# A change to a kernel

A Trainium2 kernel in raw Bass. Each change is traced through the code before it is run; then its result is given, and at the end why.

## The inputs

From the reference program:

~~~python
kernel_name = 'mk_gps_d2_gnn_r16_a4d18e'
~~~

The reference program's inputs, by name, type and shape:

~~~text
x: float32 [3125, 256]
src: int32 [50000]
dst: int32 [50000]
edge_attr_384: float32 [50000, 384]
L0_gnn_Wq: float32 [256, 256]
L0_gnn_bq: float32 [256]
L0_gnn_Wk: float32 [256, 256]
L0_gnn_bk: float32 [256]
L0_gnn_Wv: float32 [256, 256]
L0_gnn_bv: float32 [256]
L0_gnn_Wskip: float32 [256, 256]
L0_gnn_bskip: float32 [256]
L0_gnn_Wgate: float32 [1, 768]
L0_gnn_bgate: float32 [1]
L0_gnn_ln_w: float32 [256]
L0_gnn_ln_b: float32 [256]
L0_gnn_prelu_a: float32 []
L0_mix_Wqkv: float32 [256, 768]
L0_mix_Wproj: float32 [256, 256]
L0_mix_bproj: float32 [256]
L0_mix_ln_g: float32 [256]
L0_mix_ln_b: float32 [256]
L0_mix_Wg1: float32 [256, 64]
L0_mix_bg1: float32 [64]
L0_mix_Wg2: float32 [64, 256]
L0_mix_bg2: float32 [256]
L0_ffn_Wr: float32 [256, 8]
L0_ffn_br: float32 [8]
L0_ffn_W1: float32 [8, 256, 256]
L0_ffn_b1: float32 [8, 256]
L0_ffn_g1: float32 [8, 256]
L0_ffn_be1: float32 [8, 256]
L0_ffn_m1: float32 [8, 256]
L0_ffn_v1: float32 [8, 256]
L0_ffn_W2: float32 [8, 256, 256]
L0_ffn_b2: float32 [8, 256]
L0_ffn_g2: float32 [8, 256]
L0_ffn_be2: float32 [8, 256]
L0_ffn_m2: float32 [8, 256]
L0_ffn_v2: float32 [8, 256]
L0_ffn_Wo: float32 [8, 256, 256]
L0_ffn_bo: float32 [8, 256]
L1_gnn_W_edge: float32 [256, 384]
L1_gnn_b_edge: float32 [256]
L1_gnn_W_node: float32 [256, 256]
L1_gnn_b_node: float32 [256]
L1_gnn_base_weight: float32 [256, 256]
L1_gnn_spline_weight: float32 [256, 256, 7]
L1_gnn_spline_scaler: float32 [256, 256]
L1_mix_w_qkv: float32 [768, 256, 5]
L1_mix_bn_gamma: float32 [768]
L1_mix_bn_beta: float32 [768]
L1_mix_w_dw: float32 [768, 1, 5]
L1_mix_w_pw: float32 [768, 32, 1]
L1_mix_w_res: float32 [256, 512, 1]
L1_mix_b_res: float32 [256]
L1_ffn_W1: float32 [256, 1024]
L1_ffn_b1: float32 [1024]
L1_ffn_Wg: float32 [1024, 8]
L1_ffn_bg: float32 [8]
L1_ffn_Wd: float32 [8, 1024, 256]
L1_ffn_bd: float32 [8, 256]
~~~

## The kernel

This version passes the check below. Parts that the changes do not touch are left out, as marked.

~~~python
from contextlib import ExitStack
import numpy as np
import concourse.bass as bass
from concourse import mybir
from concourse.alu_op_type import AluOpType as ALU
F32 = mybir.dt.float32
I32 = mybir.dt.int32
BF16 = mybir.dt.bfloat16
ACT = mybir.ActivationFunctionType
AX = mybir.AxisListType
P = 128
N = 3125
NT = -(-N // P)
NP = NT * P
F = 256
FT = F // P
U = 5
TU = NT // U
CW = NP // 10
NC = NP // CW
E = 50000
# ... lines 22 to 26 left out
EP = ET * P
# ... lines 28 to 31 left out
HEADS = 4
HD = F // HEADS
# ... lines 34 to 45 left out
MT = MC // P
# ... lines 47 to 49 left out
        self.eng, self.sem, self.n, self.base = eng, sem, 0, 0
# ... lines 51 to 59 left out
class Stage:
# ... lines 61 to 66 left out
    def sb(self, name, shape, dt=F32):
        return self.ctx.enter_context(self.nc.sbuf_tensor(f"{self.name}_{name}", shape, dt))
    def gather_sem(self, name):
        return self.nc.alloc_semaphore(f"{self.name}_{name}")
    def sem(self, name):
        return self.ctx.enter_context(self.nc.semaphore(f"{self.name}_{name}"))
# ... lines 73 to 76 left out
        def _(sp):
            start = used[0]
            for i, n in enumerate(used):
                if i + 1 == len(used) or used[i + 1] != n + 1:
                    sp.sem_clear(range(start, n + 1))
                    start = used[i + 1] if i + 1 < len(used) else None
def tiles_in(tt):
    return [tt * U + u for u in range(U)]
def mean_and_variance(nc, c, stats, mv, work):
    even, odd = stats[:, :, 1], stats[:, :, 4]
    c(nc.vector.tensor_tensor(mv[:, :, 0], even, odd, ALU.add))
    c(nc.vector.tensor_tensor(work[:], even, odd, ALU.subtract))
    c(nc.vector.tensor_scalar(mv[:, :, 0], mv[:, :, 0], 0.5, None, ALU.mult))
    c(nc.vector.scalar_tensor_tensor(work[:], work[:], 0.25, work[:], ALU.mult, ALU.mult))
    c(nc.vector.tensor_tensor(mv[:, :, 1], stats[:, :, 2], stats[:, :, 5], ALU.add))
    c(nc.vector.scalar_tensor_tensor(mv[:, :, 1], mv[:, :, 1], 1.0 / F, work[:], ALU.mult, ALU.add))
    c(nc.vector.tensor_scalar(mv[:, :, 1], mv[:, :, 1], LN_EPS, None, ALU.add))
def layer_norm(nc, name, src, rows, cols, ident, banks, gain=None, shift=None):
    with Stage(nc, name) as st:
        stats = st.sb("stats", [P, NT, 6])
        mv = st.sb("mean_var", [P, NT, 2])
        rstd = st.sb("rstd", [P, NT])
        var_ready, std_ready, rows_ready = st.sem("var"), st.sem("std"), st.sem("rows")
        transposed, copied, own = st.sem("transposed"), st.sem("copied"), st.sem("own")
# ... lines 101 to 119 left out
            def _(pe):
                for tt in range(TU):
                    for u in range(U):
                        pe.wait_ge(rows_ready, tt * U + u + 1)
                        pe.wait_ge(copied, (tt * U + u) * FT + FT)
                        for f in range(FT):
                            nc.tensor.transpose(banks[u][:, f * P:(f + 1) * P],
                                                rows[:, bass.ds(tt * U + u, 1), f * P:(f + 1) * P],
                                                ident[:]).then_inc(transposed, 1)
# ... lines 129 to 148 left out
        rows = st.sb("rows", [P, U, n, F])
        loaded, product, added = st.sem("loaded"), st.sem("product"), st.sem("added")
# ... lines 151 to 170 left out
            def _(pe):
                pe.wait_ge(loaded, 32 * n)
                for tt in range(TU):
                    for u in range(U):
                        for j in range(n):
                            pe.wait_ge(added, (tt * U + u) * n + j + 1)
                            for f in range(FT):
                                mm = nc.tensor.matmul(bank(u * n + j), cols[:, f, bass.ds((tt * U + u) * P, P)],
                                                      w[:, j, f], start=f == 0, stop=f == FT - 1)
                            mm.then_inc(product, 1)
            @block.vector
            def _(dve):
                dve.sem_inc(added, U)
                with dve.Fori(0, TU) as tt:
                    for u in range(U):
                        dve.wait_ge(stored[u], (tt + 1) * (16 * n))
                        for j in range(n):
                            dve.wait_ge(product, (tt * U + u) * n + j + 1)
                            nc.vector.tensor_tensor(rows[:, u, j], bank(u * n + j), b[:, j], ALU.add).then_inc(added, 1)
def constants(nc, a, m, banks):
    R = ET // ROW_TILES
# ... lines 192 to 211 left out
        own, tables, turned, lines, used = (st.sem(x) for x in ("own", "tables", "turned", "lines", "used"))
# ... lines 213 to 216 left out
            def _(sp):
                sp.dma_start(dst_i[:], a["dst_tiles"]).then_inc(edges, 16)
                sp.dma_start(m.src[:], a["src_tiles"]).then_inc(nodes, 16)
                sp.dma_start(m.x[:], a["x"].rearrange("(t p) f -> p t f", p=P)).then_inc(nodes, 16)
                sp.wait_ge(nodes, 32)
# ... lines 222 to 335 left out
        to = st.sb("to", [P, UN, G * P], I32)
# ... lines 337 to 363 left out
            def _(act):
                act.sem_inc(freed, UN)
                with act.Fori(0, rounds_of(act, m)) as r:
                    for u in range(UN):
                        s = act.snap(r * UN + u)
                        t, i = step_at(act, m, s)
                        act.wait_ge(hots, s + 1)
                        act.dma_start(to[:, u], a["dst_line"][0:1, bass.ds(i * P, G * P)].to_broadcast([P, G * P])).then_inc(arrived[u], 16)
                        act.wait_ge(freed, s + 1)
                        nc.scalar.activation(ix[:, u * G:(u + 1) * G], m.src[:, bass.ds(i, G)], ACT.Copy).then_inc(index, 1)
            @block.gpsimd
            def _(pool):
                with pool.Fori(0, rounds_of(pool, m)) as r:
                    for u in range(UN):
                        pool.wait_ge(index, r * UN + (u + 1))
                        pool.wait_ge(stored[u], r * 16 + 16)
                        pool.sem_inc(gathers, 1)
                        for g in range(u * G, (u + 1) * G):
                            nc.gpsimd.indirect_dma_start(
                                out=qv[:, u, g - u * G, :], out_offset=None, in_=m.d_qv,
                                in_offset=bass.IndirectOffsetOnAxis(ap=ix[:, g:g + 1], axis=0)
                            ).then_inc(gathered[g], 16)
# ... lines 386 to 440 left out
def largest_scores(nc, a, m, banks):
    TR = ROW_TILES
    R = ET // TR
    ROW = TR * P
    with Stage(nc, "largest") as st:
        dst = st.sb("dst", [R, 3, ROW], I32)
        S = st.sb("S", [R, HEADS, ROW])
        wide = st.sb("V", [P, HEADS, ROW])
        V = wide[0:R]
        W = st.sb("W", [R, HEADS, ROW])
        bound = st.sb("bound", [R, 2, ROW])
        down = st.sb("down", [R, ROW])
# ... lines 453 to 458 left out
        loaded, own, rows, scans, turned, done, backs, kept = (
            st.sem(x) for x in ("loaded", "own", "rows", "scans", "turned", "done", "backs", "kept"))
        with nc.Block() as block:
            @block.sync
            def _(sp):
                for j, x in enumerate(("dst_scan", "before_scan", "after_scan")):
                    sp.dma_start(dst[:, j], a[x]).then_inc(loaded, 16)
                sp.wait_ge(loaded, 48)
# ... lines 467 to 488 left out
            def _(act):
                for b in range(TR):
                    act.wait_ge(backs, b + 1)
                    nc.scalar.activation(m.probs[:].rearrange("p (r b) h -> p b r h", b=TR)[:, b],
                                         banks[b][:, 0:HEADS * R].rearrange("p (h r) -> p r h", h=HEADS), ACT.Copy)
# ... lines 494 to 533 left out
def unordered_scores(nc, a, m, st, S, wide):
    R, _, ROW = S.shape
    node_of = st.sb("node_of", [P, NT])
    to = st.sb("to", [P, ROW], I32)
    mask = st.sb("mask", [P, 2, ROW])
    row = st.sb("row", [P, HEADS, ROW])
# ... lines 540 to 544 left out
    named, kept, arrived, used, maxed, stored, own, indexed, taken, gathers = (
        st.sem(x) for x in ("named", "rows_kept", "arrived", "used", "maxed", "stored", "own2", "indexed", "taken", "gathers"))
# ... lines 547 to 608 left out
def attention_sums(nc, a, m, banks):
    WIDE = F + HEADS
    with Stage(nc, "attend") as st:
# ... lines 612 to 616 left out
        weighted, multiplied, kept, hots, copied, own = (
            st.sem(x) for x in ("weighted", "multiplied", "kept", "hots", "copied", "own"))
        diff, exps, free = st.sem("diff"), st.sem("exps"), st.sem("free")
# ... lines 620 to 622 left out
            def _(sp):
                with sp.Fori(0, rounds_of(sp, m)) as r:
                    for u in range(UN):
                        t, i = step_at(sp, m, r * UN + u)
                        sp.wait_ge(weighted, r * UN + (u + 1))
                        sp.sem_inc(free, 1)
                        sp.dma_start(v[:, u], m.d_v[u][:, bass.ds(i, G), :]).then_inc(arrived[u], 16)
# ... lines 630 to 661 left out
            def _(pool):
                pool.sem_inc(hots, UN)
                pool.sem_inc(weighted, UN)
                pool.sem_inc(kept, UN)
                pool.wait_ge(exps, 1)
                with pool.Fori(0, rounds_of(pool, m)) as r:
                    for u in range(UN):
                        s = pool.snap(r * UN + u)
                        t, i = step_at(pool, m, s)
                        pool.wait_ge(multiplied, s + 1)
                        nc.gpsimd.tensor_copy(pv[:, u, :, F:WIDE], m.probs[:, bass.ds(i, G), :]).then_inc(copied, 1)
# ... lines 673 to 726 left out
def linear_attention(nc, a, m, banks):
    B = 32
    with Stage(nc, "context") as st:
# ... lines 730 to 736 left out
        loaded, product, copied, shift, exps, own = (st.sem(x) for x in ("loaded", "product", "copied", "shift", "exps", "own"))
        turned, v_made, ek_copied, v_copied, done = (st.sem(x) for x in ("turned", "v_made", "ek_copied", "v_copied", "done"))
        with nc.Block() as block:
            @block.sync
            def _(sp):
                sp.dma_start(wk[:], a["mix_wk"]).then_inc(loaded, 16)
                sp.dma_start(wv[:], a["mix_wv"]).then_inc(loaded, 16)
                sp.wait_ge(loaded, 32)
            @block.tensor
            def _(pe):
# ... lines 747 to 757 left out
                def front(t, u):
                    pe.wait_ge(ek_copied, t + 1)
                    for c in range(FT):
                        tr = nc.tensor.transpose(banks[u][:, c * P:(c + 1) * P], kT[:, c, bass.ds(t * P, P)], m.ident[:])
# ... lines 762 to 784 left out
            def _(act):
                act.sem_inc(copied, FT)
                with act.Fori(0, NC) as i:
                    for c in range(FT):
                        act.wait_ge(product, i * FT + c + 1)
                        nc.scalar.activation(kT[:, c, bass.ds(i * CW, CW)], banks[c][:, 0:CW], ACT.Copy).then_inc(copied, 1)
                act.wait_ge(shift, FT)
                for c in range(FT):
                    nc.scalar.activation(kT[:, c, 0:N], kT[:, c, 0:N], ACT.Exp, bias=top[:, c:c + 1],
                                         accum_out=total[:, c:c + 1]).then_inc(exps, 1)
                act.sem_inc(ek_copied, 2)
                with act.Fori(0, NT // 2) as half:
                    t = half * 2
                    for u in range(2):
                        act.wait_ge(turned, t + u + 1)
                        act.wait_ge(done, t + u + 1)
                        nc.scalar.activation(ek[:, u], banks[u][:, 0:F], ACT.Copy).then_inc(ek_copied, 1)
                act.wait_ge(turned, NT)
                act.wait_ge(done, NT)
                nc.scalar.activation(ek[:, 0], banks[0][:, 0:F], ACT.Copy).then_inc(ek_copied, 1)
            @block.vector
            def _(dve):
# ... lines 807 to 810 left out
                dve.wait_ge(copied, FT * NC + FT)
                for c in range(FT):
                    nc.vector.tensor_reduce(top[:, c:c + 1], kT[:, c, 0:N], AX.X, ALU.max, negate=True).then_inc(shift, 1)
# ... lines 814 to 823 left out
                c_(nc.vector.reciprocal(total[:], total[:]))
# ... lines 825 to 829 left out
def gated_mix(nc, a, m, banks):
    GH = F // 4
    with Stage(nc, "mix") as st:
# ... lines 833 to 839 left out
        gate = st.sb("gate", [P, FT, CW])
        loaded, hid, gelu, product, sig, qc, mixed = (st.sem(x) for x in ("loaded", "hid", "gelu", "product", "sig", "qc", "mixed"))
        with nc.Block() as block:
            @block.sync
            def _(sp):
                for to, x in ((wq, "mix_wq"), (wg1, "mix_wg1"), (wg2, "mix_wg2"), (bg1, "mix_bg1"), (bg2, "mix_bg2")):
                    sp.dma_start(to[:], a[x]).then_inc(loaded, 16)
                sp.wait_ge(loaded, 80)
            @block.tensor
            def _(pe):
                pe.wait_ge(loaded, 80)
                with pe.Fori(0, NC // 2) as ii:
                    for u in range(2):
                        pe.wait_ge(gelu, ii * 2 + u + 1)
                        for f in range(FT):
                            mm = nc.tensor.matmul(banks[u][0:GH, 0:CW], wg1[:, f], m.big[:, f, bass.ds((ii * 2 + u) * CW, CW)],
                                                  start=f == 0, stop=f == FT - 1)
                        mm.then_inc(hid, 1)
                with pe.Fori(0, NC) as i:
                    for c in range(FT):
                        pe.wait_ge(qc, i * FT + c + 1)
                        for f in range(FT):
                            mm = nc.tensor.matmul(banks[2 + c][:, 0:CW], wq[:, f, c * P:(c + 1) * P],
                                                  m.xT[:, f, bass.ds(i * CW, CW)], start=f == 0, stop=f == FT - 1)
# ... lines 864 to 869 left out
                    for c in range(FT):
                        pe.wait_ge(qc, i * FT + c + 1 + FT)
                        pe.wait_ge(mixed, i * FT + c + 1)
                        nc.tensor.matmul(banks[6 + c][:, 0:CW], m.context[:, c], qT[:, c], start=True, stop=True).then_inc(product, 1)
            @block.scalar
            def _(act):
# ... lines 876 to 883 left out
                with act.Fori(0, NC) as i:
                    for c in range(FT):
                        act.wait_ge(product, i * 6 + 3 + c)
                        act.wait_ge(mixed, i * FT + c + 1)
                        nc.scalar.activation(gate[:, c], banks[4 + c][:, 0:CW], ACT.Sigmoid, bias=bg2[:, c:c + 1]).then_inc(sig, 1)
            @block.vector
            def _(dve):
                dve.sem_inc(qc, FT)
                dve.sem_inc(mixed, FT)
                with dve.Fori(0, NC) as i:
                    for c in range(FT):
                        dve.wait_ge(product, i * 6 + 1 + c)
                        dve.wait_ge(mixed, i * FT + c + 1)
                        nc.vector.tensor_copy(qT[:, c], banks[2 + c][:, 0:CW]).then_inc(qc, 1)
                    for c in range(FT):
                        dve.wait_ge(product, i * 6 + 5 + c)
                        dve.wait_ge(sig, i * FT + c + 1 + FT)
# ... lines 901 to 1023 stand in the diff
    act_exp()
    c(nc.vector.tensor_reduce(total[:], w[:], AX.X, ALU.add))
    c(nc.vector.reciprocal(total[:], total[:]))
    c(nc.vector.tensor_tensor(w[:], w[:], total[:].unsqueeze(2).to_broadcast(list(w.shape)), ALU.mult))
def soft_experts(nc, a, m, banks):
    CH = 2 * CW
    with Stage(nc, "soft") as st:
        wr = st.sb("wr", [P, FT, XQ])
        br = st.sb("br", [P, XQ])
        bo = st.sb("bo", [XQ, F])
        z = st.sb("z", [P, NT, XQ])
        w = st.sb("w", [P, NT, XQ])
        top = st.sb("top", [P, NT])
        total = st.sb("total", [P, NT])
        wT = st.sb("wT", [XQ, NP])
# ... lines 1039 to 1041 left out
        W = st.sb("W", [P, 2, 3, FT, F])
        h1 = st.sb("h1", [P, FT, CH])
        h2 = st.sb("h2", [P, FT, CH])
        loaded, own, logits, zs, exps, std, scales, wts, turned, wcopy = (
            st.sem(x) for x in ("loaded", "own", "logits", "zs", "exps", "std", "scales", "wts", "turned", "wcopy"))
# ... lines 1047 to 1050 left out
        with nc.Block() as block:
            @block.sync
            def _(sp):
# ... lines 1054 to 1059 left out
                with sp.Fori(0, XQ // 2) as ee:
                    for j in range(2):
                        sp.wait_ge(w_used, ee * 2 + j + 1)
                        for k, x in enumerate(("ffn_w1", "ffn_w2", "ffn_wo")):
                            sp.dma_start(W[:, j, k], a[x][bass.ds(ee * 2 + j, 1)].rearrange("e p f n -> p (e f) n")).then_inc(wload[j], 16)
            @block.gpsimd
            def _(pool):
                pool.sem_inc(w_used, 2)
                nc.gpsimd.memset(m.sums[:], 0.0)
            @block.tensor
            def _(pe):
                pe.wait_ge(loaded, 80)
                for t in range(NT):
                    for f in range(FT):
                        mm = nc.tensor.matmul(banks[0][:, t * XQ:(t + 1) * XQ], m.xT[:, f, t * P:(t + 1) * P], wr[:, f],
# ... lines 1075 to 1077 left out
                for tt in range(TU):
                    for u in range(U):
                        pe.wait_ge(wcopy, tt * U + u + 1)
                        nc.tensor.matmul(banks[4 + u % 2][0:XQ, 0:P], w[:, bass.ds(tt * U + u, 1), :].rearrange("p t e -> p (t e)"),
                                         m.ident[:], start=True, stop=True).then_inc(turned, 1)
# ... lines 1083 to 1087 left out
                with pe.Fori(0, XQ // 2) as ee:
                    for j in range(2):
                        pe.wait_ge(wload[j], ee * 48 + 48)
                        pe.sem_inc(begun, 1)
                        with pe.Fori(0, TU) as ch:
                            n = (ee * 2 + j) * TU + ch
                            for layer, (src, dst) in enumerate(((m.xT, h1), (h1, h2))):
                                for hf in range(2):
                                    for c in range(FT):
# ... lines 1097 to 1100 left out
                                        for f in range(FT):
                                            cols = m.xT[:, f, bass.ds(ch * CH + hf * CW, CW)] if layer == 0 else h1[:, f, hf * CW:(hf + 1) * CW]
# ... lines 1103 to 1112 left out
                        pe.wait_ge(outs, (ee * 2 + j) * (TU * U) + TU * U)
                        pe.sem_inc(w_used, 1)
            @block.scalar
            def _(act):
                act.sem_inc(relu, HSLOTS)
                act.wait_ge(std, 1)
                nc.scalar.activation(sc[:], sc[:], ACT.Sqrt).then_inc(std, 1)
# ... lines 1120 to 1122 left out
                with act.Fori(0, TU) as tt:
                    for u in range(U):
                        act.wait_ge(turned, tt * (2 * U) + 2 * u + 1)
                        nc.scalar.activation(wT[:, bass.ds((tt * U + u) * P, P)], banks[4 + u % 2][0:XQ, 0:P], ACT.Copy).then_inc(wcopy, 1)
                act.wait_ge(scales, 1)
                with act.Fori(0, XQ) as e:
                    with act.Fori(0, TU) as ch:
                        n = e * TU + ch
                        for layer, dst in enumerate((h1, h2)):
                            for hf in range(2):
                                for c in range(FT):
# ... lines 1134 to 1136 left out
                                    nc.scalar.activation(dst[:, c, hf * CW:(hf + 1) * CW], banks[k % HSLOTS][:, 0:CW], ACT.Relu,
                                                         scale=sc[:, layer, bass.ds(e, 1), c], bias=bi[:, layer, bass.ds(e, 1), c]).then_inc(relu, 1)
            @block.vector
            def _(dve):
# ... lines 1141 to 1145 left out
                nc.vector.tensor_scalar(scv, raw[:, :, 4], BN_EPS, None, ALU.add).then_inc(std, 1)
# ... lines 1147 to 1173 left out
def edge_convolution(nc, a, m, banks):
    with Stage(nc, "conv") as st:
# ... lines 1176 to 1183 left out
        loaded, index, made, ready, multiplied, kept, biased = (
            st.sem(x) for x in ("w", "index", "made", "ready", "multiplied", "kept", "biased"))
        gathers, free = st.sem("gathers"), st.sem("free")
# ... lines 1187 to 1192 left out
            def _(sp):
                sp.dma_start(w[:], a["gnn1_wedge"]).then_inc(loaded, 16)
                sp.dma_start(b[:], a["gnn1_bedge"]).then_inc(loaded, 16)
                with sp.Fori(0, rounds_of(sp, m)) as r:
                    for u in range(UN):
                        t, i = step_at(sp, m, r * UN + u)
                        sp.wait_ge(made, r * UN + (u + 1))
                        sp.sem_inc(free, 1)
                        sp.dma_start(eT[:, u], a["edges"][:, bass.ds(i, G)]).then_inc(arrived[u], 16)
            @block.scalar
            def _(act):
                with act.Fori(0, rounds_of(act, m)) as r:
                    for u in range(UN):
                        t, i = step_at(act, m, r * UN + u)
                        act.wait_ge(ready, r * UN + (u + 1))
                        nc.scalar.activation(ix[:, u * G:(u + 1) * G], m.src[:, bass.ds(i, G)], ACT.Copy).then_inc(index, 1)
            @block.gpsimd
            def _(pool):
                with pool.Fori(0, rounds_of(pool, m)) as r:
                    for u in range(UN):
                        pool.wait_ge(index, r * UN + (u + 1))
                        pool.sem_inc(gathers, 1)
                        for g in range(G):
                            nc.gpsimd.indirect_dma_start(
                                out=h[:, u, g, :], out_offset=None, in_=m.d_h,
                                in_offset=bass.IndirectOffsetOnAxis(ap=ix[:, u * G + g:u * G + g + 1], axis=0)
                            ).then_inc(gathered[u * G + g], 16)
# ... lines 1220 to 1287 left out
def spline_layer(nc, a, m, banks):
    SETS = 3
    assert NT % SETS == 1
    with Stage(nc, "spline") as st:
# ... lines 1292 to 1300 left out
        loaded, turned, copied, own, own_act, parts, bases, made, added, knots = (
            st.sem(x) for x in ("loaded", "turned", "copied", "own", "own_act", "parts", "bases", "made", "added", "knots"))
        with nc.Block() as block:
            @block.sync
            def _(sp):
                for to, x in ((wb, "base_w"), (ws, "spline_w"), (scaler, "spline_scaler")):
                    sp.dma_start(to[:], a[x]).then_inc(loaded, 16)
                sp.wait_ge(loaded, 48)
            @block.tensor
            def _(pe):
                pe.wait_ge(loaded, 48)
                pe.sem_inc(made, SETS)
                def turn(t, u):
                    pe.wait_ge(copied, t + 1)
                    for f in range(FT):
                        tr = nc.tensor.transpose(banks[u][:, f * P:(f + 1) * P], m.sums[:, bass.ds(t, 1), f * P:(f + 1) * P], m.ident[:])
# ... lines 1317 to 1387 left out
def ball_attention(nc, a, m, banks):
# ... lines 1389 to 1392 left out
    with Stage(nc, "ball") as st:
# ... lines 1394 to 1403 left out
        junk = st.sb("junk", [P, 2, 3, 512])
        junk2 = st.sb("junk2", [P, 512])
        stats = st.sb("stats", [P, MT, NC, 6])
        mv = st.sb("mv", [P, MT, 2])
# ... lines 1408 to 1416 left out
        loaded, own, own_act = st.sem("loaded"), st.sem("own"), st.sem("own_act")
# ... lines 1418 to 1422 left out
        nsq, nroot, orot, ocopy, resed, ftd, tanh = (st.sem(x) for x in ("nsq", "nroot", "orot", "ocopy", "resed", "ftd", "tanh"))
        with nc.Block() as block:
            @block.sync
            def _(sp):
                for to, x in ((w[:], "ball_w"), (gb[:], "ball_bn"), (wdw[:], "ball_wdw"), (mix[:, :, 1], "ball_wpw"),
                              (wres[:], "ball_wres"), (bres[:], "ball_bres")):
                    sp.dma_start(to, a[x]).then_inc(loaded, 16)
                sp.wait_ge(loaded, 16 * 6)
            @block.scalar
            def _(act):
                with act.Fori(0, TU) as tt:
                    for t in tiles_in(tt):
                        nc.scalar.activation(out[:, bass.ds(t, 1), 0:F].rearrange("p t f -> p (t f)"),
                                             m.rows[:, bass.ds(t, 1), :].rearrange("p t f -> p (t f)"), ACT.Square,
                                             accum_out=norm[:, bass.ds(t, 1)]).then_inc(sq_done, 1)
# ... lines 1438 to 1499 left out
            def _(dve):
# ... lines 1501 to 1547 left out
                def body(t, u):
# ... lines 1549 to 1561 left out
                    for b in range(3):
                        to = z[:, u].rearrange("p (h k n) -> p h k n", h=2, k=MT)[:, :, 2 * b:2 * b + 2]
# ... lines 1564 to 1612 left out
            def _(pe):
                pe.wait_ge(loaded, 96)
                pe.sem_inc(tcopied, 1)
                for tt in range(TU):
                    for u in range(U):
                        pe.wait_ge(scaled, tt * U + u + 1)
                        pe.wait_ge(tcopied, tt * U + u + 1)
                        for f in range(FT):
                            tr = nc.tensor.transpose(banks[u][:, f * P:(f + 1) * P], m.rows[:, bass.ds(tt * U + u, 1), f * P:(f + 1) * P], m.ident[:])
# ... lines 1622 to 1658 left out
                def turn(t, u):
                    pe.wait_ge(ocopy, t + 1)
                    for k in range(OT):
                        tr = nc.tensor.transpose(banks[u][:, k * P:(k + 1) * P],
# ... lines 1663 to 1677 left out
def top_expert(nc, a, m, banks):
# ... lines 1679 to 1684 left out
    with Stage(nc, "top") as st:
# ... lines 1686 to 1695 left out
        before = st.sb("before", [P, P])
        ones = st.sb("ones", [P, P])
# ... lines 1698 to 1709 left out
        loaded, own, hid, gelu, logits, z_kept, zs, exps, chosen, counted, placed, zeroed, made = (
            st.sem(x) for x in ("loaded", "own", "hid", "gelu", "logits", "z_kept", "zs", "exps", "chosen", "counted",
                                "placed", "zeroed", "made"))
# ... lines 1713 to 1716 left out
            def _(sp):
                for to, x in ((w1, "top_w1"), (b1, "top_b1"), (wg, "top_wg"), (bg, "top_bg"), (bd, "top_bd")):
                    sp.dma_start(to[:], a[x]).then_inc(loaded, 16)
                for e in range(XQ):
                    sp.dma_start(wd[:, e], a["top_wd"][e]).then_inc(experts, 16)
                for j in range(0, SLOTS, 2):
                    sp.dma_start(sorted_rows[j * P:(j + 2) * P, :].rearrange("(j p) f -> p j f", p=P),
                                 m.zeros[:].rearrange("p (j f) -> p j f", j=2)).then_inc(zeroed, 16)
                sp.wait_ge(zeroed, 16 * (SLOTS // 2))
                sp.wait_ge(experts, 16 * XQ)
# ... lines 1727 to 1830 left out
        turned, copied, hid2, gelu2, y_made, y_kept, stored, added, own2 = (
# ... lines 1832 to 1835 left out
        with nc.Block() as block:
            @block.sync
            def _(sp):
# ... lines 1839 to 1850 left out
                for t in range(0, NT - 1, U):
                    n = min(U, NT - 1 - t)
                    sp.wait_ge(added, t + n)
                    sp.dma_start(m.out[t * P:(t + n) * P, :].rearrange("(t p) f -> p t f", p=P), m.x[:, t:t + n, :]).then_inc(stored, 16)
                sp.wait_ge(added, NT)
# ... lines 1856 to 1858 left out
            def _(pe):
                pe.sem_inc(y_made, 1)
                with pe.Fori(0, QUADS // 2) as qq:
                    for u in range(2):
                        q = qq * 2 + u
                        pe.wait_ge(arrived[u], (qq + 1) * 16)
                        pe.wait_ge(copied, q * FT + FT)
                        for f in range(FT):
                            for j in range(QT):
                                tr = nc.tensor.transpose(banks[f][:, j * P:(j + 1) * P], xs[:, u, j, f * P:(f + 1) * P], m.ident[:])
                        tr.then_inc(turned, 1)
                        pe.wait_ge(copied, q * FT + 2 * FT)
# ... lines 1871 to 1886 left out
            def _(act):
                act.sem_inc(copied, FT)
                act.sem_inc(gelu2, 2)
                with act.Fori(0, QUADS // 2) as qq:
                    for u in range(2):
# ... lines 1892 to 1894 left out
                        for f in range(FT):
                            nc.scalar.activation(xsT[:, f], banks[f][:, 0:QW], ACT.Copy).then_inc(copied, 1)
# ... lines 1897 to 1901 left out
            def _(pool):
                for u in range(2):
                    pool.wait_ge(y_stored[u], 16 + 16 * (QUADS // 2))
                for t in range(NT):
                    if t >= RING:
                        pool.wait_ge(added, t - RING + 1)
                    nc.gpsimd.indirect_dma_start(
                        out=yx[:, t % RING, :], out_offset=None, in_=sorted_out,
                        in_offset=bass.IndirectOffsetOnAxis(ap=slot[:, t:t + 1], axis=0)).then_inc(gathered[t % RING], 16)
            @block.vector
            def _(dve):
                dve.sem_inc(y_kept, 4)
                dve.sem_inc(hid2, 1)
                with dve.Fori(0, QUADS // 2) as qq:
                    for u in range(2):
                        dve.wait_ge(y_stored[u], qq * 16 + 16)
                        for j in range(QT):
# ... lines 1919 to 1921 left out
                            nc.vector.tensor_tensor(y[:, u, j].unsqueeze(1), banks[4 + j][:, 0:F].unsqueeze(1), bd[:, bass.ds(e, 1), :], ALU.add).then_inc(y_kept, 1)
                for t in range(NT):
                    dve.wait_ge(gathered[t % RING], 16 * (t // RING + 1))
                    nc.vector.scalar_tensor_tensor(m.x[:, t], yx[:, t % RING], top[:, t:t + 1], m.x[:, t], ALU.mult, ALU.add).then_inc(added, 1)
class Memory:
    pass
def network(nc, a, out):
    ctx = ExitStack()
    with ctx:
        m = Memory()
        def sb(name, shape, dt=F32):
            return ctx.enter_context(nc.sbuf_tensor(name, shape, dt))
        banks = [ctx.enter_context(nc.psum_tensor(f"bank{i}", [P, 512], F32)) for i in range(8)]
        m.out = out
        m.ident = sb("ident", [P, P])
        m.zeros = sb("zeros", [P, 512])
        m.x = sb("x", [P, NT, F])
        m.rows = sb("rows", [P, NT, F])
        m.xT = sb("xT", [P, FT, NP])
        edge_ctx = ctx.enter_context(ExitStack())
        m.sums = edge_ctx.enter_context(nc.sbuf_tensor("sums", [P, NT, F + HEADS], F32))
        step_ctx = edge_ctx.enter_context(ExitStack())
        m.node_no, m.node, m.src, m.dst, m.steps, m.rounds, m.unsorted = (
            step_ctx.enter_context(nc.sbuf_tensor(name, shape, dt)) for name, shape, dt in (
                ("node_no", [P, NP], F32), ("node", [P, NT], F32),
                ("src", [P, ET], I32), ("dst", [P, ET], F32), ("steps", [1, STEPS], I32), ("rounds", [1, 2], I32),
# ... lines 1948 to 1950 left out
        m.d_k, m.d_h = (nc.dram_tensor(f"table_{x}", (NP, F), F32, kind="Internal").ap() for x in "kh")
        m.d_qv = nc.dram_tensor("table_qv", (NP, 2 * F), F32, kind="Internal").ap()
        m.d_v = [nc.dram_tensor(f"edge_v{u}", (P, ET, F), F32, kind="Internal").ap() for u in range(UN)]
        constants(nc, a, m, banks)
        layer_norm(nc, "norm0", m.x, m.rows, m.xT, m.ident, banks)
        with nc.sbuf_tensor("probs", [P, ET, HEADS], F32) as m.probs, nc.sbuf_tensor("scores", [P, HEADS, ET], F32) as m.scores:
            node_tables(nc, "qkv", m.xT, [a["gnn_wq"], a["gnn_wk"], a["gnn_wv"]], [a["gnn_bq"], a["gnn_bk"], a["gnn_bv"]],
                        [m.d_qv[:, 0:F], m.d_k, m.d_qv[:, F:2 * F]], banks)
            edge_scores(nc, a, m, banks)
            largest_scores(nc, a, m, banks)
            attention_sums(nc, a, m, banks)
        with nc.sbuf_tensor("big", [P, FT, NP], F32) as m.big:
            with nc.sbuf_tensor("context", [P, FT, P], F32) as m.context, nc.sbuf_tensor("gain", [P, 2, FT], F32) as gain:
                linear_attention(nc, a, m, banks)
                load_small(nc, gain, a["mix_ln"])
# ... lines 1966 to 1972 stand in the diff
        node_tables(nc, "h", m.xT, [a["gnn1_wnode"]], [a["gnn1_bnode"]], [m.d_h], banks)
        edge_convolution(nc, a, m, banks)
        step_ctx.close()
        spline_layer(nc, a, m, banks)
        edge_ctx.close()
        recycle_semaphores(nc)
        ball_attention(nc, a, m, banks)
        layer_norm(nc, "norm3", m.x, m.rows, m.xT, m.ident, banks)
        top_expert(nc, a, m, banks)
def load_small(nc, to, src):
    with Stage(nc, "small") as st:
        loaded = st.sem("loaded")
        with nc.Block() as block:
            @block.sync
            def _(sp):
                sp.dma_start(to[:], src).then_inc(loaded, 16)
                sp.wait_ge(loaded, 16)
# ... lines 1990 to 1997 left out
def _layouts(i):
# ... lines 1999 to 2001 left out
    src = np.concatenate([f["src"], np.zeros(EP - E, np.int32)])
    dst = np.concatenate([f["dst"], np.full(EP - E, NOWHERE, np.int32)])
    a["src_tiles"], a["dst_tiles"] = src.reshape(ET, P).T, dst.reshape(ET, P).T
# ... lines 2005 to 2013 left out
    a["gnn_wskip"], a["gnn_bskip"] = _kxn(f["L0_gnn_Wskip"].T), _row(f["L0_gnn_bskip"])
    a["gnn_wgate"] = _row(f["L0_gnn_Wgate"].reshape(3, F))
    a["gnn_bgate"], a["gnn_slope"] = _row(f["L0_gnn_bgate"]), _row(f["L0_gnn_prelu_a"].reshape(1))
    a["gnn_ln_w"], a["gnn_ln_b"] = _row(f["L0_gnn_ln_w"]), _row(f["L0_gnn_ln_b"])
    for j, n in enumerate("qkv"):
        a[f"mix_w{n}"] = _kxn(f["L0_mix_Wqkv"][:, j * F:(j + 1) * F])
    a["mix_wproj"], a["mix_bproj"] = _kxn(f["L0_mix_Wproj"]), _row(f["L0_mix_bproj"])
# ... lines 2021 to 2060 left out
~~~

## The check

Each version is built for the chip and then run in the instruction-level simulator with its race detector on. The run must end, and the outputs must be finite and agree with the reference within bounds. A version can fail by a data race, a semaphore race, a deadlock, NaN or inf, wrong values, a read of memory that it has not written, or a refusal by the build. The simulator fills memory that was never written with NaN and refuses most reads of bytes that still belong to an earlier tile.

## Change 1, to the kernel above

~~~diff
--- before.py
+++ after.py
@@ -901,123 +901,179 @@
                         nc.vector.tensor_tensor(m.big[:, c, bass.ds(i * CW, CW)], banks[6 + c][:, 0:CW], gate[:, c],
                                                 ALU.mult).then_inc(mixed, 1)
 def first_update(nc, a, m, banks):
+    SK = 4
+    WIDE = F + 1
     with Stage(nc, "update") as st:
-        names = ("gnn_wskip", "mix_wproj")
-        w = st.sb("w", [P, 2, FT, F])
-        rows = st.sb("rows", [P, 6, F])
+        w = st.sb("w", [P, 2, FT, WIDE])
+        rows = st.sb("rows", [P, 6, WIDE])
         wgate = st.sb("wgate", [P, 3, F])
         bgate = st.sb("bgate", [P, 1])
         slope = st.sb("slope", [P, 1])
-        skip = m.rows
+        ones = st.sb("ones", [1, P])
+        bend = st.sb("bend", [P, P])
+        diff = m.rows
         inv = st.sb("inv", [P, NT, HEADS])
         dots = st.sb("dots", [P, 2, NT])
         g = st.sb("g", [P, NT])
-        res = st.sb("res", [P, NT, F])
-        neg = m.rows
-        mixed = m.xT[:].rearrange("p f n -> p (f n)").rearrange("p (t f) -> p t f", f=F)
+        res = m.sums[:, :, 0:F]
+        junk = st.sb("junk", [P, F])
+        scaled = st.sb("scaled", [P, 3, F])
+        normed = st.sb("normed", [P, 3, F])
+        up = st.sb("up", [P, 2, F])
+        down = st.sb("down", [P, 2, F])
         stats = st.sb("stats", [P, NT, 6])
         mv = st.sb("mv", [P, NT, 2])
         rstd = st.sb("rstd", [P, NT])
-        loaded, skipped, kept, own, z_ready, gate_ready, var_ready, std_ready, projected, added = (
-            st.sem(x) for x in ("loaded", "skipped", "kept", "own", "z", "gate", "var", "std", "projected", "added"))
+        loaded, own, weights, inverse, skipped, kept, resed, dotted, z_ready, gate_ready = (
+            st.sem(x) for x in ("loaded", "own", "weights", "inverse", "skipped", "kept", "resed", "dotted", "z", "gate"))
+        var_ready, std_ready, centred, scaled_up, shifted, bent, projected, added = (
+            st.sem(x) for x in ("var", "std", "centred", "scaled_up", "shifted", "bent", "projected", "added"))
+        noted = st.sem("noted")
+        rows_ready, transposed, copied = st.sem("rows_ready"), st.sem("transposed"), st.sem("copied")
         LOADS = 9
-        def row(k):
-            return rows[:, k].unsqueeze(1).to_broadcast([P, NT, F])
         with nc.Block() as block:
             @block.sync
             def _(sp):
-                for j, x in enumerate(names):
-                    sp.dma_start(w[:, j], a[x]).then_inc(loaded, 16)
-                for j, x in enumerate(("gnn_bskip", "gnn_ln_w", "gnn_ln_b", "mix_bproj")):
-                    sp.dma_start(rows[:, j], a[x]).then_inc(loaded, 16)
+                for j, x in enumerate(("gnn_wskip", "mix_wproj")):
+                    sp.dma_start(w[:, j, :, 0:F], a[x]).then_inc(loaded, 16)
+                for j, x in enumerate(("gnn_bskip", "mix_bproj", "gnn_ln_w", "gnn_ln_b")):
+                    sp.dma_start(rows[:, j, 0:F], a[x]).then_inc(loaded, 16)
                 sp.dma_start(wgate[:], a["gnn_wgate"]).then_inc(loaded, 16)
                 sp.dma_start(bgate[:], a["gnn_bgate"]).then_inc(loaded, 16)
                 sp.dma_start(slope[:], a["gnn_slope"]).then_inc(loaded, 16)
                 sp.wait_ge(loaded, 16 * LOADS)
             @block.tensor
             def _(pe):
-                pe.wait_ge(loaded, 16 * LOADS)
-                for j, (src, sem, free) in enumerate(((m.xT, skipped, kept), (m.big, projected, added))):
-                    if j:
-                        pe.wait_ge(kept, NT + U)
-                    for tt in range(TU):
-                        for u in range(U):
-                            pe.wait_ge(free, tt * U + u + 1)
-                            for f in range(FT):
-                                mm = nc.tensor.matmul(banks[u][:, 0:F], src[:, f, bass.ds((tt * U + u) * P, P)], w[:, j, f],
-                                                      start=f == 0, stop=f == FT - 1)
-                            mm.then_inc(sem, 1)
+                pe.wait_ge(weights, 1)
+                for t in range(NT):
+                    if t >= SK:
+                        pe.wait_ge(kept, t - SK + 1)
+                    for f in range(FT):
+                        nc.tensor.matmul(banks[t % SK][:, 0:WIDE], m.xT[:, f, t * P:(t + 1) * P], w[:, 0, f], start=f == 0, stop=False)
+                    nc.tensor.matmul(banks[t % SK][:, 0:WIDE], ones[:], rows[0:1, 0], start=False, stop=True).then_inc(skipped, 1)
+                for t in range(NT):
+                    if t >= 2:
+                        pe.wait_ge(added, t - 1)
+                    to = banks[4 + t % 2][:, 0:F]
+                    for f in range(FT):
+                        nc.tensor.matmul(to, m.big[:, f, t * P:(t + 1) * P], w[:, 1, f, 0:F], start=f == 0, stop=False)
+                    nc.tensor.matmul(to, ones[:], rows[0:1, 1, 0:F], start=False, stop=False)
+                    pe.wait_ge(bent, 2 * t + 2)
+                    nc.tensor.matmul(to, m.ident[:], up[:, t % 2], start=False, stop=False)
+                    nc.tensor.matmul(to, bend[:], down[:, t % 2], start=False, stop=True).then_inc(projected, 1)
+                for t in range(NT):
+                    pe.wait_ge(rows_ready, t + 1)
+                    if t >= 2:
+                        pe.wait_ge(copied, t - 1)
+                    for f in range(FT):
+                        tr = nc.tensor.transpose(banks[6 + t % 2][:, f * P:(f + 1) * P], m.rows[:, t, f * P:(f + 1) * P], m.ident[:])
+                    tr.then_inc(transposed, 1)
+            @block.gpsimd
+            def _(pool):
+                pool.wait_ge(inverse, 1)
+                for t in range(NT):
+                    nc.gpsimd.tensor_tensor(res[:, t].rearrange("p (h d) -> p h d", h=HEADS),
+                                            m.sums[:, t, 0:F].rearrange("p (h d) -> p h d", h=HEADS),
+                                            inv[:, t].unsqueeze(2).to_broadcast([P, HEADS, HD]), ALU.mult).then_inc(resed, 1)
+                for t in range(NT):
+                    pool.wait_ge(scaled_up, t + 1)
+                    if t >= 3:
+                        pool.wait_ge(bent, 2 * (t - 3) + 2)
+                    nc.gpsimd.tensor_tensor(normed[:, t % 3], scaled[:, t % 3], rows[:, 3, 0:F], ALU.add).then_inc(shifted, 1)
             @block.scalar
             def _(act):
-                act.sem_inc(added, U)
                 act.wait_ge(loaded, 16 * LOADS)
-                act.wait_ge(skipped, NT)
-                with act.Fori(0, TU) as tt:
-                    for u in range(U):
-                        act.wait_ge(projected, tt * U + u + 1)
-                        nc.scalar.activation(mixed[:, bass.ds(tt * U + u, 1), :], banks[u][:, 0:F].unsqueeze(1), ACT.Copy).then_inc(added, 1)
+                for t in range(NT):
+                    act.wait_ge(skipped, t + 1)
+                    nc.scalar.activation(dots[:, 0, t:t + 1], banks[t % SK][:, F:WIDE], ACT.Copy).then_inc(noted, 1)
                 act.wait_ge(z_ready, 1)
                 nc.scalar.activation(g[:], dots[:, 0], ACT.Sigmoid, bias=bgate[:]).then_inc(gate_ready, 1)
                 act.wait_ge(var_ready, 1)
                 nc.scalar.activation(rstd[:], mv[:, :, 1], ACT.Sqrt).then_inc(std_ready, 1)
+                def scale(t):
+                    act.wait_ge(centred, t + 1)
+                    if t >= 3:
+                        act.wait_ge(shifted, t - 2)
+                    nc.scalar.activation(scaled[:, t % 3], res[:, t], ACT.Identity, scale=rstd[:, t:t + 1]).then_inc(scaled_up, 1)
+                scale(0)
+                for t in range(NT):
+                    if t + 1 < NT:
+                        scale(t + 1)
+                    act.wait_ge(shifted, t + 1)
+                    if t >= 2:
+                        act.wait_ge(projected, t - 1)
+                    nc.scalar.activation(up[:, t % 2], normed[:, t % 3], ACT.Relu).then_inc(bent, 1)
+                    nc.scalar.activation(down[:, t % 2], normed[:, t % 3], ACT.Relu, scale=-1.0).then_inc(bent, 1)
+                act.wait_ge(var_ready, 2)
+                nc.scalar.activation(rstd[:], mv[:, :, 1], ACT.Sqrt).then_inc(std_ready, 1)
+                for t in range(NT):
+                    act.wait_ge(transposed, t + 1)
+                    nc.scalar.activation(m.xT[:, :, t * P:(t + 1) * P], banks[6 + t % 2][:, 0:F].rearrange("p (f n) -> p f n", f=FT),
+                                         ACT.Copy).then_inc(copied, 1)
             @block.vector
             def _(dve):
                 c = Chain(dve, own)
-                dve.sem_inc(kept, U)
-                dve.wait_ge(loaded, 16 * LOADS)
-                c(nc.vector.tensor_tensor(rows[:, 4], wgate[:, 0], wgate[:, 2], ALU.add))
-                c(nc.vector.tensor_tensor(rows[:, 5], wgate[:, 1], wgate[:, 2], ALU.subtract))
-                with dve.Fori(0, TU) as tt:
-                    for u in range(U):
-                        dve.wait_ge(skipped, tt * U + u + 1)
-                        nc.vector.tensor_tensor(skip[:, bass.ds(tt * U + u, 1), :], banks[u][:, 0:F].unsqueeze(1),
-                                                rows[:, 0:1], ALU.add).then_inc(kept, 1)
+                c(nc.vector.memset(ones[:], 1.0))
                 c(nc.vector.tensor_scalar(inv[:], m.sums[:, :, F:F + HEADS], 1.0 / BIG, None, ALU.max))
                 c(nc.vector.reciprocal(inv[:], inv[:]))
-                with dve.Fori(0, TU) as tt:
-                    for t in tiles_in(tt):
-                        r = res[:, bass.ds(t, 1), :].rearrange("p t (h d) -> p (t h) d", h=HEADS)
-                        nc.vector.tensor_tensor(r, m.sums[:, bass.ds(t, 1), 0:F].rearrange("p t (h d) -> p (t h) d", h=HEADS),
-                                                inv[:, bass.ds(t, 1), :].rearrange("p t h -> p (t h)").unsqueeze(2).to_broadcast([P, HEADS, HD]),
-                                                ALU.mult).then_inc(own, 1)
+                dve.sem_inc(inverse, 1)
+                dve.wait_ge(loaded, 16 * LOADS)
+                c(nc.vector.tensor_tensor(rows[:, 4, 0:F], wgate[:, 0], wgate[:, 2], ALU.add))
+                for f in range(FT):
+                    c(nc.vector.scalar_tensor_tensor(junk[:], w[:, 0, f, 0:F], 1.0, rows[:, 4, 0:F], ALU.mult, ALU.mult,
+                                                     accum_out=w[:, 0, f, F:WIDE]))
+                c(nc.vector.scalar_tensor_tensor(junk[:], rows[:, 0, 0:F], 1.0, rows[:, 4, 0:F], ALU.mult, ALU.mult,
+                                                 accum_out=rows[:, 0, F:WIDE]))
+                dve.sem_inc(weights, 1)
+                c(nc.vector.tensor_tensor(rows[:, 5, 0:F], wgate[:, 1], wgate[:, 2], ALU.subtract))
+                c(nc.vector.tensor_scalar(slope[:], slope[:], -1.0, None, ALU.mult))
+                c(nc.vector.tensor_scalar(bend[:], m.ident[:], slope[:], None, ALU.mult))
+                for t in range(NT):
+                    dve.wait_ge(resed, t + 1)
+                    nc.vector.scalar_tensor_tensor(junk[:], res[:, t], 1.0, rows[:, 5, 0:F], ALU.mult, ALU.mult,
+                                                   accum_out=dots[:, 1, t:t + 1]).then_inc(dotted, 1)
+                    dve.wait_ge(dotted, t + 1)
+                    dve.wait_ge(noted, t + 1)
+                    nc.vector.tensor_tensor(diff[:, t], banks[t % SK][:, 0:F], res[:, t], ALU.subtract).then_inc(kept, 1)
+                dve.wait_ge(kept, NT)
+                nc.vector.tensor_tensor(dots[:, 0], dots[:, 0], dots[:, 1], ALU.add).then_inc(z_ready, 1)
+                dve.wait_ge(gate_ready, 1)
+                for t in range(NT):
+                    nc.vector.scalar_tensor_tensor(res[:, t], diff[:, t], g[:, t:t + 1], res[:, t], ALU.mult, ALU.add).then_inc(own, 1)
+                c.n += NT
+                for t in range(NT):
+                    dve.wait_ge(own, c.n - NT + t + 1)
+                    nc.vector.bn_stats(stats[:, t:t + 1, :], res[:, t:t + 1, :]).then_inc(own, 1)
                 c.n += NT
                 dve.wait_ge(own, c.n)
-                dve.wait_ge(kept, NT + U)
-                for j, part in enumerate((skip, res)):
-                    c(nc.vector.tensor_tensor(m.sums[:, :, 0:F], part[:], row(4 + j), ALU.mult))
-                    c(nc.vector.tensor_reduce(dots[:, j], m.sums[:, :, 0:F], AX.X, ALU.add))
-                nc.vector.tensor_tensor(dots[:, 0], dots[:, 0], dots[:, 1], ALU.add).then_inc(z_ready, 1)
-                c(nc.vector.tensor_tensor(skip[:], skip[:], res[:], ALU.subtract))
-                dve.wait_ge(gate_ready, 1)
-                with dve.Fori(0, TU) as tt:
-                    for t in tiles_in(tt):
-                        nc.vector.scalar_tensor_tensor(res[:, bass.ds(t, 1), :], skip[:, bass.ds(t, 1), :], g[:, bass.ds(t, 1)],
-                                                       res[:, bass.ds(t, 1), :], ALU.mult, ALU.add).then_inc(own, 1)
+                mean_and_variance(nc, c, stats, mv, g)
+                dve.sem_inc(var_ready, 1)
+                def centre(t):
+                    nc.vector.scalar_tensor_tensor(res[:, t], res[:, t], mv[:, t, 0:1], rows[:, 2, 0:F],
+                                                   ALU.subtract, ALU.mult).then_inc(centred, 1)
+                dve.wait_ge(std_ready, 1)
+                c(nc.vector.reciprocal(rstd[:], rstd[:]))
+                for t in range(3):
+                    centre(t)
+                for t in range(NT):
+                    if t + 3 < NT:
+                        centre(t + 3)
+                    dve.wait_ge(projected, t + 1)
+                    nc.vector.tensor_tensor(m.x[:, t], m.x[:, t], banks[4 + t % 2][:, 0:F], ALU.add).then_inc(added, 1)
+                    if t:
+                        dve.wait_ge(added, t)
+                        nc.vector.bn_stats(stats[:, t - 1:t, :], m.x[:, t - 1:t, :]).then_inc(own, 1)
+                dve.wait_ge(added, NT)
+                nc.vector.bn_stats(stats[:, NT - 1:NT, :], m.x[:, NT - 1:NT, :]).then_inc(own, 1)
                 c.n += NT
                 dve.wait_ge(own, c.n)
-                with dve.Fori(0, TU) as tt:
-                    for t in tiles_in(tt):
-                        nc.vector.bn_stats(stats[:, bass.ds(t, 1), :], res[:, bass.ds(t, 1), :]).then_inc(own, 1)
-                c.n += NT
-                dve.wait_ge(own, c.n)
-                mean_and_variance(nc, c, stats, mv, rstd)
+                mean_and_variance(nc, c, stats, mv, g)
                 dve.sem_inc(var_ready, 1)
-                dve.wait_ge(std_ready, 1)
+                dve.wait_ge(std_ready, 2)
                 c(nc.vector.reciprocal(rstd[:], rstd[:]))
-                with dve.Fori(0, TU) as tt:
-                    for t in tiles_in(tt):
-                        nc.vector.tensor_scalar(res[:, bass.ds(t, 1), :], res[:, bass.ds(t, 1), :], mv[:, bass.ds(t, 1), 0],
-                                                rstd[:, bass.ds(t, 1)], ALU.subtract, ALU.mult).then_inc(own, 1)
-                c.n += NT
-                dve.wait_ge(own, c.n)
-                c(nc.vector.tensor_tensor(res[:], res[:], row(1), ALU.mult))
-                c(nc.vector.tensor_tensor(res[:], res[:], row(2), ALU.add))
-                c(nc.vector.tensor_scalar(neg[:], res[:], 0.0, slope[:], ALU.min, ALU.mult))
-                c(nc.vector.scalar_tensor_tensor(res[:], res[:], 0.0, neg[:], ALU.max, ALU.add))
-                c(nc.vector.tensor_tensor(m.x[:], m.x[:], row(3), ALU.add))
-                c(nc.vector.tensor_tensor(m.x[:], m.x[:], res[:], ALU.add))
-                dve.wait_ge(added, NT + U)
-                c(nc.vector.tensor_tensor(m.x[:], m.x[:], mixed[:], ALU.add))
+                for t in range(NT):
+                    nc.vector.tensor_scalar(m.rows[:, t], m.x[:, t], mv[:, t, 0:1], rstd[:, t:t + 1],
+                                            ALU.subtract, ALU.mult).then_inc(rows_ready, 1)
 def softmax_rows(nc, c, act_exp, z, w, top, total):
     c(nc.vector.tensor_reduce(top[:], z[:], AX.X, ALU.max))
     c(nc.vector.tensor_tensor(z[:], z[:], top[:].unsqueeze(2).to_broadcast(list(z.shape)), ALU.subtract))
@@ -1966,7 +2022,6 @@
                 layer_norm(nc, "norm_mix", m.rows, m.rows, m.big, m.ident, banks, gain[:, 0], gain[:, 1])
                 gated_mix(nc, a, m, banks)
             first_update(nc, a, m, banks)
-        layer_norm(nc, "norm1", m.x, m.rows, m.xT, m.ident, banks)
         soft_experts(nc, a, m, banks)
         recycle_semaphores(nc)
         layer_norm(nc, "norm2", m.x, m.rows, m.xT, m.ident, banks)
~~~

### Trace

1. The diff by hunk.
 - Allocations: `w` and `rows` widen to 257 columns; new `ones`, `bend`, `junk`, `scaled`, `normed`, `up`, `down`; `res` moves to `m.sums[:, :, 0:F]`; `diff` is `m.rows`.
 - Semaphores: about eleven added.
 - sync: loads go into columns 0:F.
 - tensor: skip on banks 0-3, projection on banks 4-5, transposes on banks 6-7.
 - gpsimd: new block, `res` scaling and the `+ rows[:, 3]` add.
 - scalar: `dots` copies, sigmoid, sqrt, `scale`, two Relus, second sqrt, copies into `m.xT`.
 - vector: weight products, `diff`, gate, statistics, centring, residual add, the norm1 rows.
 - network: `layer_norm(nc, "norm1", ...)` removed.

2. Constants: N=3125, NT=25, NP=3200, F=256, FT=2, U=5, TU=5, CW=320, HEADS=4, HD=64. LOADS is 2+4+3 = 9, total 144. The loads write `w[:, j, :, 0:F]` and rows 0..3: 0 bskip, 1 mix_bproj, 2 ln_w, 3 ln_b. `centre` uses row 2 (gain), Pool uses row 3 (shift), PE uses rows 0 and 1. The indices agree.

3. Space: the removed `res` [P,25,256] frees 25600 bytes. Added: `junk` 1 KiB, `scaled` and `normed` 3 KiB each, `up` and `down` 2 KiB each, `ones` and `bend` 512 bytes each, about 12 KiB. The footprint shrinks.

4. Skip matmul on PE. Does `weights` cover everything PE reads? Vector runs `c(memset(ones))`, the `inv` ops, then `dve.wait_ge(loaded, 144)`, the row-4 sum, the accumulations into `w[:, 0, f, F:WIDE]` and `rows[:, 0, F:WIDE]`, then `dve.sem_inc(weights, 1)`. Is that increment after completion? It is a sequencer instruction, and the Trainium skill (PSUM page) says such an increment may fire while earlier work is in flight. Everything rests on `Chain`, whose body (lines 51-59) is left out; its uses show it consuming instructions back to back with dependencies, e.g. `mean_and_variance` feeds `mv` from op to op, and `c(tensor_reduce)` then `c(reciprocal)` in `softmax_rows`, so a call must wait for its own increment, at the end or before the next call. The old code has `mean_and_variance(...)` followed by `dve.sem_inc(var_ready, 1)`, with Scalar reading `mv` straight after; that needs the wait inside the call. The same pattern carries `inverse` and `weights`.

5. `own` counts. After the gate loop `c.n += NT`; bn_stats of t waits `c.n - 25 + t + 1`, so t=0 waits base+1 and t=24 waits base+25. While it waits, the bn_stats themselves also increment `own`: at t=1, the wait base+2 with 25 gate increments plus one stats increment. Could a stats increment meet a gate's wait? Vector's queue is FIFO and all 25 gates are issued before the first stats; the ops complete in order, so base+k is reached by gate k first. Then `c.n += NT; wait c.n` gives base+50. The residual section: stats for t=0..23 inside the loop and t=24 after, 25 in total, matched by `c.n += NT`. Between them only `c(reciprocal)` uses `own`, already waited. The counts close.

6. PE skip operands. `banks[t % 4][:, 0:257]` is 1028 bytes, inside one bank. `m.xT[:, f, t*128:...]` is stationary with 128 columns; `w[:, 0, f]` is [128,257]. The bias uses `ones` [1,128] and `rows[0:1, 0]` [1,257], K=1. `start` only at f=0, `stop` on the bias. Each bank holds one group. Legal.

7. Bank reuse and collision in banks 0-3. For t: PE done → `skipped`=t+1 → Scalar copies column 256 → `noted`=t+1 → Vector waits `noted` ≥ t+1, then reads 0:256 → `kept`=t+1. PE for t=4 waits `kept` ≥ 1. Scalar's read precedes Vector's by `noted`, so the two never read one bank together. Vector does not wait `skipped` itself; `noted` carries it. Last trip t=24 waits kept≥21, bank 0. Closed.

8. Pool's in-place multiply: `res` reads and writes the same bytes of `m.sums`. `inv` waited by `inverse`. Vector's `inv` reads `m.sums[:, :, 256:260]`, disjoint. Pool operands are all SBUF. Vector reads `res[:, t]` after `resed` ≥ t+1. `junk` is rewritten each trip on Vector without a read: successive writes; at t+1 Vector has waited `dotted` t+1, so the earlier write is complete. The first loop write follows Chain-waited ops.

9. `m.rows` as `diff`: its earlier contents, the norm_mix rows, were consumed in earlier stages. `dots[:, 0]` add: is Scalar's `noted` covered? Vector waited noted≥25 by t=24. `dots[:, 1]` by dotted≥25. `z_ready`, then Scalar's `g`, `gate_ready`. Gate reads `diff` after kept≥25 on the same engine. Good.

10. `mean_and_variance(nc, c, stats, mv, g)`: `g` is [P,25], rewritten after the gate ops, which the `own` wait completed. Legal. Then Scalar Sqrt into `rstd`, `std_ready`=1, Vector `reciprocal`, then `centre(0..2)`.

11. Scale: Scalar reads `rstd` after `centred` ≥ 1, issued after Chain's waited reciprocal. `scaled[t%3]` reuse waits `shifted` ≥ t-2, i.e. Pool add t-3 done. `normed[t%3]` reuse waits bent ≥ 2(t-3)+2, both Relus of t-3. `up[t%2]` waits projected ≥ t-1, i.e. t-2 done. PE waits bent ≥ 2t+2. Sign: down = relu(-n), `bend` = -slope·I, giving slope·min(n,0). Right, with bend diagonal.

12. Deadlock. Scalar t=0: scale(0), scale(1) need centred 2; Vector gives three first. Trip t: scale(t+1) needs centred t+2; Vector before waiting projected t+1 has issued t+4. At t=3, scale(4) needs shifted ≥ 2: Scalar already waited shifted 3. Projected t for PE needs added ≥ t-1, Vector's in-order add. Trip t=24: no scale. No cycle.

13. Centring versus `mv` and `rstd` second use. The second `mean_and_variance` writes `mv` after all centres completed: added 25 implies projected, scaled, centred. `rstd` is rewritten by Scalar after its scales, `var_ready` 2. Scalar's earlier `rstd` reads precede through shifted. `stats` rewrite at t=0: first readers were Chain-waited. Bank 4/5: PE t≥2 waits added ≥ t-1. Bn_stats of `m.x[t-1]` waits added ≥ t. Good.

14. norm1 tail. Vector writes `m.rows[:, t]` after its `diff` reads; PE transposes two 128-column halves into bank 6/7 after rows_ready; Scalar copies to `m.xT` after `transposed`. PE's skip reads of `m.xT` finished, since `kept` preceded. Bank 6 reuse waits copied ≥ t-1. Layout [p, f, n] matches `m.xT[:, :, t*128:...]`. LN_EPS lies in `mean_and_variance`, and norm1 had no gain. Does soft_experts need rows? `m.rows` is written as before. It also memsets `m.sums` in its own block, after this one.

15. bn_stats feature: `bn_stats(stats[:, t:t+1, :], res[:, t:t+1, :])` keeps the 3-D form, with stride 260 in `m.sums`; one tile, contiguous 256. The width of the source tensor changed. `centre` passes `mv[:, t, 0:1]` as [P,1] scalar, correct shape.

16. Numerical question: padding rows. Tile 24 has 75 padding rows with dst NOWHERE; `inv` is clamped by max(sum, 1/BIG), so finite. The sum `res·row5` plus `skip·row4`, with row 4 folded through weight and bias, equals the former dots. Fold order changes rounding only. The reciprocal argument in `rstd` has LN_EPS.

17. Forecast: no fault found. The riskiest access is Vector's read of `banks[t % SK]` beside Scalar's column read, closed by `dve.wait_ge(noted, t + 1)`. What remains open is the semaphore supply and the omitted `Chain` body. The version is expected to pass.

Verdict before the run: it passes the check (chance of passing: 77 in 100).

### Result

The version passed the check. It also gave the right result on a Trainium2 chip.

## Why change 1 passed

A near version failed with a data race:

~~~text
PsumBankConflict: PSUM bank conflict (core 0): Activation READ(bank0) and the earlier DVE READ(bank0) both use PSUM bank 0, partitions 0-31, and nothing orders them: the earlier instruction is DVE instruction #1648 and engine Activation is only synchronized with DVE instructions through #1643.
Prior Instruction I-5216 : DVE TensorTensor wait:S[update_skipped]>=1 out=[dt.float32@rows_set:[[6400, 128], [1, 256]]] in=[dt.float32@bank0_set:[[512, 128], [1, 256]], dt.float32@sums_set:[[6500, 128], [1, 256]]] op=AluOpType.subtract  update:S[update_kept]++1
[cut]
~~~

From that version to this one:

~~~diff
--- before.py
+++ after.py
@@ -929,4 +929,5 @@
         var_ready, std_ready, centred, scaled_up, shifted, bent, projected, added = (
             st.sem(x) for x in ("var", "std", "centred", "scaled_up", "shifted", "bent", "projected", "added"))
+        noted = st.sem("noted")
         rows_ready, transposed, copied = st.sem("rows_ready"), st.sem("transposed"), st.sem("copied")
         LOADS = 9
@@ -947,5 +948,5 @@
                 for t in range(NT):
                     if t >= SK:
-                        pe.wait_ge(kept, 2 * (t - SK) + 2)
+                        pe.wait_ge(kept, t - SK + 1)
                     for f in range(FT):
                         nc.tensor.matmul(banks[t % SK][:, 0:WIDE], m.xT[:, f, t * P:(t + 1) * P], w[:, 0, f], start=f == 0, stop=False)
@@ -985,5 +986,5 @@
                 for t in range(NT):
                     act.wait_ge(skipped, t + 1)
-                    nc.scalar.activation(dots[:, 0, t:t + 1], banks[t % SK][:, F:WIDE], ACT.Copy).then_inc(kept, 1)
+                    nc.scalar.activation(dots[:, 0, t:t + 1], banks[t % SK][:, F:WIDE], ACT.Copy).then_inc(noted, 1)
                 act.wait_ge(z_ready, 1)
                 nc.scalar.activation(g[:], dots[:, 0], ACT.Sigmoid, bias=bgate[:]).then_inc(gate_ready, 1)
@@ -1033,7 +1034,7 @@
                                                    accum_out=dots[:, 1, t:t + 1]).then_inc(dotted, 1)
                     dve.wait_ge(dotted, t + 1)
-                    dve.wait_ge(skipped, t + 1)
+                    dve.wait_ge(noted, t + 1)
                     nc.vector.tensor_tensor(diff[:, t], banks[t % SK][:, 0:F], res[:, t], ALU.subtract).then_inc(kept, 1)
-                dve.wait_ge(kept, 2 * NT)
+                dve.wait_ge(kept, NT)
                 nc.vector.tensor_tensor(dots[:, 0], dots[:, 0], dots[:, 1], ALU.add).then_inc(z_ready, 1)
                 dve.wait_ge(gate_ready, 1)
~~~

The likeliest break was the skip loop, where two engines read the same PSUM bank. Scalar copies column `F:WIDE` of `banks[t % SK]` into `dots`, and Vector subtracts from columns `0:F` of that bank. The columns are disjoint, but the bank and partitions are the same. The Trainium skill (PSUM page) states that a ScalarE read beside a VectorE read of one bank and quadrant collides.

The line that orders them is `dve.wait_ge(noted, t + 1)`: Scalar raises `noted` only when its read completes. PE then reuses the bank after `pe.wait_ge(kept, t - SK + 1)`, and `kept` is now raised by Vector alone, so it follows both reads.

In the near version both engines waited only for `skipped`, and both raised `kept`. The message shows this: a DVE TensorTensor with `wait:S[update_skipped]>=1`, reading bank 0 and updating `update_kept`, against an Activation READ of bank 0, with "nothing orders them". The Activation instruction is not printed by name; the Scalar copy into `dots` is the likely one. The message and the skill page agree on the rule.

The passing version also ran correctly on the chip.

The trace in hindsight. The forecast was right, and step 7 decided it: `skipped`, then `noted`, then `kept`. Three steps are false in a detail, and none of them bears on the verdict. Step 1 counts "about eleven" new semaphores; the diff adds twelve. Step 5 says that between the two rounds of statistics "only `c(reciprocal)` uses `own`", but `mean_and_variance` also runs through `c` there. Step 16 gives the 75 padding rows of tile 24 "dst NOWHERE", but those are node rows, and the printed `np.full(EP - E, NOWHERE, np.int32)` fills the padding edges.

Two other claims hold on recount. Step 5 says of the residual statistics "stats for t=0..23 inside the loop and t=24 after": the counts are right at 25, and its earlier "base+k is reached by gate k first" stands too. Step 12 says "Scalar already waited shifted 3" at trip 3: before `scale(4)` Scalar has waited `shifted` for trips 0 to 2, which is 3, so that holds.

Step 4 infers the left-out `Chain` body; the result supports that inference. The `sem_inc` doubt is settled for these runs.

To carry over. When two engines read different columns of one PSUM bank, check for a semaphore ordering the reads themselves, not only each reader after the matmul and the next matmul after both.
